# Weight and transpose prologue of the QKV phase reordered per k-tile; attention batch loop unrolled and FFN prefetch slots moved earlier

A Trainium2 kernel in raw Bass, reviewed for correctness before it was run.

## The reference

~~~python
import numpy as np
import jax
import jax.numpy as jnp
def _softmax(x, axis=-1):
    return jax.nn.softmax(x, axis=axis)
def _gelu(x):
    return jax.nn.gelu(x, approximate=True)
def _silu(x):
    return jax.nn.silu(x)
def _sigmoid(x):
    return jax.nn.sigmoid(x)
def _layernorm(x, axis=-1, eps=1e-05):
    m = jnp.mean(x, axis=axis, keepdims=True)
    v = jnp.var(x, axis=axis, keepdims=True)
    return (x - m) / jnp.sqrt(v + eps)
def _scatter_add(tgt, idx, src, axis=0):
    return tgt.at[idx].add(src)
def _segment_sum(src, seg, n):
    return jax.ops.segment_sum(src, seg, n)
kernel_name = 'mk_sandwich_d1_jaxref_r2_dba93c'
def setup_inputs(seed: int=0):
    np.random.seed(seed)
    _w = jnp.asarray
    def _L0_attn_setup():
        import math
        import jax, jax.numpy as jnp
        import numpy as np
        B, S, D, H = (2, 1024, 512, 16)
        HD = D // H
        key = jax.random.key(seed)
        k1, k2, k3 = jax.random.split(key, 3)
        h = jax.random.normal(k1, (B, S, D), dtype=jnp.float32)
        Wqvk = jax.random.normal(k2, (D, 3 * D), dtype=jnp.float32) * (1.0 / math.sqrt(D))
        Wo = jax.random.normal(k3, (D, D), dtype=jnp.float32) * (1.0 / math.sqrt(D))
        return {'h': h, 'Wqvk': Wqvk, 'Wo': Wo}
    _L0_attn_in = _L0_attn_setup()
    def _L0_ffn_setup():
        import jax, jax.numpy as jnp
        import numpy as np
        B, S, D_MODEL, D_FF = (4, 1024, 512, 2048)
        def _quantum_transform(hidden, theta, w_real, w_imag):
            imag = w_imag * jnp.sin(theta + hidden * 0.1)
            quantum_phase = jnp.cos(theta) * w_real + jnp.sin(theta) * w_imag
            return hidden + quantum_phase * imag * 0.1
        key = jax.random.key(seed)
        ks = jax.random.split(key, 8)
        return {'x': jax.random.normal(ks[0], (B, S, D_MODEL), dtype=jnp.float32), 'W1': jax.random.normal(ks[1], (D_MODEL, D_FF), dtype=jnp.float32) * (1.0 / np.sqrt(D_MODEL)), 'b1': jnp.zeros((D_FF,), dtype=jnp.float32), 'quantum_phases': jax.random.normal(ks[2], (D_FF,), dtype=jnp.float32) * (2.0 * np.pi), 'quantum_weights_real': jax.random.normal(ks[3], (D_FF,), dtype=jnp.float32) * 0.1, 'quantum_weights_imag': jax.random.normal(ks[4], (D_FF,), dtype=jnp.float32) * 0.1, 'W2': jax.random.normal(ks[5], (D_FF, D_MODEL), dtype=jnp.float32) * (1.0 / np.sqrt(D_FF)), 'b2': jnp.zeros((D_MODEL,), dtype=jnp.float32)}
    _L0_ffn_in = _L0_ffn_setup()
    _d = {'L0_attn_h': _L0_attn_in['h'], 'L0_attn_Wqvk': _L0_attn_in['Wqvk'], 'L0_attn_Wo': _L0_attn_in['Wo'], 'L0_ffn_W1': _L0_ffn_in['W1'], 'L0_ffn_b1': _L0_ffn_in['b1'], 'L0_ffn_quantum_phases': _L0_ffn_in['quantum_phases'], 'L0_ffn_quantum_weights_real': _L0_ffn_in['quantum_weights_real'], 'L0_ffn_quantum_weights_imag': _L0_ffn_in['quantum_weights_imag'], 'L0_ffn_W2': _L0_ffn_in['W2'], 'L0_ffn_b2': _L0_ffn_in['b2']}
    _x0 = _d['L0_attn_h']
    _d['L0_attn_h'] = jax.random.normal(jax.random.fold_in(jax.random.key(seed), 1), (8, 1024, 512), dtype=_x0.dtype)
    del _x0
    return _d
def reference(L0_attn_h, L0_attn_Wqvk, L0_attn_Wo, L0_ffn_W1, L0_ffn_b1, L0_ffn_quantum_phases, L0_ffn_quantum_weights_real, L0_ffn_quantum_weights_imag, L0_ffn_W2, L0_ffn_b2):
    def _L0_attn_ref(h, Wqvk, Wo):
        import math
        import jax, jax.numpy as jnp
        import numpy as np
        B, S, D, H = (2, 1024, 512, 16)
        HD = D // H
        b, s, d = h.shape
        qvk = (h @ Wqvk).reshape(b, s, 3, H, HD)
        q, v, k = (qvk[:, :, 0], qvk[:, :, 1], qvk[:, :, 2])
        scores = jnp.einsum('bshi,bthi->bsth', q, k)
        mask = jnp.where(jnp.arange(s)[None, :] > jnp.arange(s)[:, None], jnp.float32(-jnp.inf), jnp.float32(0.0))
        scores = scores + mask[None, :, :, None]
        scores = scores / math.sqrt(d)
        weights = jax.nn.softmax(scores, axis=2)
        wv = jnp.einsum('bsth,bthi->bshi', weights, v).reshape(b, s, d)
        return wv @ Wo
    def _L0_ffn_ref(x, W1, b1, quantum_phases, quantum_weights_real, quantum_weights_imag, W2, b2):
        import jax, jax.numpy as jnp
        import numpy as np
        B, S, D_MODEL, D_FF = (4, 1024, 512, 2048)
        def _quantum_transform(hidden, theta, w_real, w_imag):
            imag = w_imag * jnp.sin(theta + hidden * 0.1)
            quantum_phase = jnp.cos(theta) * w_real + jnp.sin(theta) * w_imag
            return hidden + quantum_phase * imag * 0.1
        hidden = jnp.einsum('bsd,df->bsf', x, W1) + b1
        q = _quantum_transform(hidden, quantum_phases, quantum_weights_real, quantum_weights_imag)
        act = jax.nn.relu(q)
        return jnp.einsum('bsf,fd->bsd', act, W2) + b2
    x = L0_attn_h
    x = x + _layernorm(_L0_attn_ref(_layernorm(x, axis=-1), L0_attn_Wqvk, L0_attn_Wo), axis=-1)
    x = x + _layernorm(_L0_ffn_ref(_layernorm(x, axis=-1), L0_ffn_W1, L0_ffn_b1, L0_ffn_quantum_phases, L0_ffn_quantum_weights_real, L0_ffn_quantum_weights_imag, L0_ffn_W2, L0_ffn_b2), axis=-1)
    return x
_drawn_inputs = setup_inputs
def setup_inputs(seed=0):
    import zlib
    import numpy as np
    out = dict(_drawn_inputs(seed))
    spreads = {'L0_ffn_b1': (0.0, 0.1), 'L0_ffn_b2': (0.0, 0.1)}
    factors = {'L0_ffn_quantum_phases': 8.0,
     'L0_ffn_quantum_weights_real': 39.4,
     'L0_ffn_quantum_weights_imag': 8.0}
    for name, (base, spread) in spreads.items():
        noise = np.random.default_rng([zlib.crc32(name.encode()), seed]).standard_normal(out[name].shape)
        drawn = base * np.exp(spread * noise) if base else spread * noise
        out[name] = jnp.asarray(drawn.astype(out[name].dtype))
    for name, factor in factors.items():
        out[name] = (out[name] * factor).astype(out[name].dtype)
    return out
~~~

## The kernel before

This version passed the check below.

Parts that the change does not touch are left out, as marked.

~~~python
import math
from contextlib import ExitStack
from dataclasses import dataclass
import concourse.bass as bass
from concourse import mybir
F32 = mybir.dt.float32
F32R = mybir.dt.float32r
BF16 = mybir.dt.bfloat16
F16 = mybir.dt.float16
I32 = mybir.dt.int32
ALU = mybir.AluOpType
ACT = mybir.ActivationFunctionType
AX_X = mybir.AxisListType.X
P = 128
BATCH, SEQ, D = 8, 1024, 512
HEADS, HD = 16, 32
FF = 2048
CH = 512
TPC = CH // P
KT = D // P
NF = FF // P
SLOPE = 0.1
CPB = SEQ // CH
NCH = BATCH * CPB
HPG = P // HD
GROUPS = HEADS // HPG
EPS = 1e-5
VP = 2
VF = HD + 1
VH = VP * VF
VROW = HEADS * VH
START = 1
MASKED = -1e30
PASSES = ((0, 0), (0, 1), (1, 0))
XS, WS, QS = 32.0, 4096.0, 2.0 ** -14
EXPONENT = 0x7F800000
TINY = 2.0 ** -60
# ... lines 38 to 46 left out
PIECES_W = 9
LIMIT = {0: 0, 1: 1, 2: 1, 3: 1, 4: 1, 5: 2, 6: 2, 7: 2, 8: 2}
MAX_AT_OUTPUT = [(2 + n // 2, (3, 9)[n % 2]) for n in range(PIECES_W)]
SPLIT_AT_OUTPUT = [(8, 3), (8, 9), (9, 3), (9, 9)] + [(n, 3) for n in range(10, 15)]
JOBS = {at: job for job, at in enumerate(MAX_AT_OUTPUT + SPLIT_AT_OUTPUT)}
SCALE_CHUNK = 7
VEC_CHUNK = 2
# ... lines 54 to 69 left out
QT = SEQ // P
QC = 256
TQ = QC // P
NC = SEQ // QC
STEPS = [(c, j) for c in range(NC) for j in range(TQ * (c + 1))]
NS = len(STEPS)
SPLIT_OF = [sum(1 for cc, jj in STEPS[:k] if jj >= TQ * cc or jj % 2) for k in range(NS)]
SPLITS = SPLIT_OF[-1] + 1
LAST_OF_C = [max(k for k, (c, _j) in enumerate(STEPS) if c == cc) for cc in range(NC)]
UNITS = GROUPS
# ... lines 80 to 87 left out
LAG = 6
TURN_AT = [k + LAG + 2 for k in LAST_OF_C]
PIECES = score_pieces()
NEXT_AT = dict(enumerate((1, 2, 2, 2, 1, 3, 1, 3, 2, 3, 1, 3, 2, 2, 1, 2, 1), 3))
OWN_AT = {0: 2, 1: 2, 2: 2}
MAX_EARLY_AT, MAX_LATE_AT = 12, 3
V_FREE_AT = LAG + 1
Q_FREE_AT = LAST_OF_C[CH // QC - 1] + 1
K_FREE_AT = max(k for k, (_c, j) in enumerate(STEPS) if j < TPC) + 1
WO_AT = list(range(10, 10 + 8 * QT, 8))
WO_AT_LAST = [10, 15, 20, 21, 25, 26, 28, 29]
OWN_BANK = {3: 0, 4: 1, 5: 2, 6: 3}
WO_STATS, WO_OUT, WO_STORE = 2, 6, 7
LAST_OUT, LAST_STORE = 3, 4
ROOT_STEPS = 8
ROOT_AT = {(2, 1): (0,), (3, 0): (1,), (3, 1): (2,), (4, 0): (3,), (4, 1): (4,), (5, 0): (5,), (5, 1): (6,), (6, 0): (7,)}
ROOT_BITS, ROOT_NEAR, ROOT_GAIN = 0x5F1FFFF9, 2.38924456, 0.703952253
assert all(TURN_AT[t // TQ] < at < 2 * NS + TURN_AT[t // TQ] for t, at in enumerate(WO_AT))
TAIL = WO_AT_LAST[-1] + LAST_STORE + 1 - NS
assert sum(NEXT_AT.values()) + sum(OWN_AT.values()) == len(PIECES)
FIRST_OF_SECOND = next(m for m, (i, _half, _heads, _n) in enumerate(PIECES) if i >= TPC)
assert sum(n for k, n in NEXT_AT.items() if k < MAX_EARLY_AT) >= FIRST_OF_SECOND
SECOND_HALF_AT = LAST_OF_C[CH // QC - 1] + 1
AHEAD = [("piece", m) for m in range(len(PIECES))] + [("max", 0), ("max", 1)]
KQ = 3 * HD
KM = KQ + 2
MS = 2.0 ** 14
class Feed:
    def __init__(self, nc, ctx):
        def sb(name, shape, dt=F32):
            return ctx.enter_context(nc.sbuf_tensor("s_" + name, shape, dt))
        def sem(name):
            return ctx.enter_context(nc.semaphore("s_" + name))
# ... lines 121 to 162 left out
class Units:
    def __init__(self, nc, ctx):
        def sb(name, shape, dt=F32):
            return ctx.enter_context(nc.sbuf_tensor("u_" + name, shape, dt))
        def sem(name):
            return ctx.enter_context(nc.semaphore("u_" + name))
# ... lines 169 to 231 left out
def qkv_phase(nc, x, w_qvk, w_o, w1, w2, vectors, weights, units, qk_parts, v_parts):
    MM = 12
    QK = 8
    BANKS = 6
    STAGE = 4
    FIRST_PIECES = (3, 3, 3, 3, 3, 3, 3, 3, 4, 4, 4, 4)
    LOAD_CHUNK = 10
    SLOTS = 3
    PEELED = 7
    QKV_SCALED, ANGLES = KT + 6, KT + 17
    SCALED = ANGLES + 9 + 4
    TWO_PI = 2 * math.pi
    PI_IN = 3.1415925
    ROUND = 1.5 * 2 ** 23
# ... lines 246 to 248 left out
    ROOM = 1 / 256
    SCHED = [("mm", m) for m in range(6)] + [("tr", 0), ("mm", 6), ("tr", 1), ("mm", 7), ("tr", 2), ("mm", 8),
                                             ("tr", 3), ("mm", 9), ("mm", 10), ("mm", 11)]
    ctx = ExitStack()
    with ctx:
        def sb(name, shape, dt=F32):
            return ctx.enter_context(nc.sbuf_tensor(name, shape, dt))
        def sem(name):
            return ctx.enter_context(nc.semaphore("q_" + name))
# ... lines 258 to 287 left out
        pt = ctx.enter_context(nc.psum_tensor("q_pt", [P, 2, CH], F32))
        pm = ctx.enter_context(nc.psum_tensor("q_pm", [P, BANKS, CH], F32))
# ... lines 290 to 295 left out
        ve_done, rstd_done = sem("ve_done"), sem("rstd_done")
        tr_done, tr_hi, tr_lo = sem("tr_done"), sem("tr_hi"), sem("tr_lo")
        mm_done, out_hi, out_lo = sem("mm_done"), sem("out_hi"), sem("out_lo")
        stored = [sem(f"stored{n}") for n in range(STAGE)]
# ... lines 300 to 321 left out
        with nc.Block() as block:
            @block.sync
            def _(sp):
# ... lines 325 to 407 left out
                load(1, 1)
                with sp.Fori(0, BATCH - PEELED) as i:
                    for e in range(2):
                        sp.wait_ge(tr_done, KT * (2 * i + e) + KT)
                        load(2 * i + e + 2, e)
                        store(i, e)
                for job in range(SLOTS):
                    load_piece(job)
                for i in range(BATCH - PEELED, BATCH):
                    for e in range(2):
                        if i < BATCH - 1:
                            sp.wait_ge(tr_done, KT * (2 * i + e) + KT)
                            load(2 * i + e + 2, e)
# ... lines 421 to 432 left out
            def _(pool):
# ... lines 434 to 461 left out
                pool.wait_ge(units.const, 8)
                with pool.Fori(0, BATCH - 1) as i:
                    for e in range(2):
                        rstd_of(2 * i + e + 1, 1 - e)
                rstd_of(NCH - 1, 1)
            @block.vector
            def _(dve):
# ... lines 469 to 489 left out
                def transposed_lo(n, e, k, src):
                    dve.wait_ge(tr_hi, KT * n + k + 1)
                    dve.scalar_tensor_tensor(xT[:, e, 1, k, :], src, XS, xT[:, e, 0, k, :], ALU.mult, ALU.subtract
                                             ).then_inc(tr_lo, 1)
                def chunk(i, e, last):
                    n = 2 * i + e
                    if not last:
                        ln_stats(n + 1, 1 - e, i + 1 + e)
                    for kind, m in SCHED:
# ... lines 499 to 505 left out
                        if m < QK:
                            dve.scalar_tensor_tensor(stage[:, m % STAGE, 1], pm[:, m % BANKS, :], QS,
                                                     stage[:, m % STAGE, 0], ALU.mult, ALU.subtract
                                                     ).then_inc(out_lo, 1)
                        else:
                            t = m - QK
                            dve.scalar_tensor_tensor(vstage[:, t, :, 1, 0:HD],
                                                     pm[:, m % BANKS, :].rearrange("p (h f) -> p h f", f=HD), QS,
                                                     vstage[:, t, :, 0, 0:HD], ALU.mult, ALU.subtract
                                                     ).then_inc(out_lo, 1)
# ... lines 516 to 606 left out
                        coefficients()
                    if n == SCALE_CHUNK and m == 1:
                        largest_of_all()
                    if n == SCALE_CHUNK and m == 9:
                        scales()
                    job = job_at(n, m)
                    if job in (0, PIECES_W):
                        centre(job)
                    if job is not None and job < PIECES_W:
                        largest(job)
                    job = job_at(n, m - 1)
                    if job is not None and job >= PIECES_W:
                        piece_low(job)
                dve.sem_inc(out_lo, MM)
                ln_stats(0, 0, 1)
                ln_apply(0, 0)
                for k in range(KT):
                    transposed_lo(0, 0, k, pm[:, k, :])
                for k in range(KT):
                    dve.wait_ge(w_loaded[k], 16)
                    then(dve.tensor_reduce(amax[:, k:k + 1], raw[:, k, :], AX_X, ALU.max, apply_absolute_value=True))
                power_of_two_steps(dve, then, amax[:, :], top[:, :], (top_turned, 1), pt[0:1, 0, 0:P], top_row[:, :],
                                   (top_spread, 1), pt[:, 1, 0:1], q_pow2[:, :], q_scale[:, :])
                for k in range(KT):
                    dve.wait_ge(w_hi, k + 1)
                    dve.scalar_tensor_tensor(w[:, 1, k, :], raw[:, k, :], q_scale[:, :], w[:, 0, k, :], ALU.mult,
                                             ALU.subtract).then_inc(w_lo, 1)
                dve.wait_ge(vec_turned, 1)
                then(dve.tensor_copy(weights.vec[:, :, :].rearrange("p v f -> p (v f)"), pt[:, 0, P:P + 4 * NF]))
                with dve.Fori(0, BATCH - PEELED) as i:
                    for e in range(2):
                        chunk(i, e, False)
                for n in range(NCH - 2 * PEELED, NCH):
                    chunk(n // 2, n % 2, n == NCH - 1)
            @block.scalar
            def _(act):
                def transposed_hi(n, e, k, src):
                    act.wait_ge(tr_done, KT * n + k + 1)
                    act.activation(xT[:, e, 0, k, :], src, ACT.Identity, scale=XS).then_inc(tr_hi, 1)
                def chunk(i, e, last):
                    n = 2 * i + e
                    for kind, m in SCHED:
# ... lines 649 to 653 left out
                        if m < QK:
                            act.wait_ge(stored[m % STAGE], 16 * (2 * n + m // STAGE) + START)
                            act.activation(stage[:, m % STAGE, 0], pm[:, m % BANKS, :], ACT.Identity, scale=QS
                                           ).then_inc(out_hi, 1)
                        else:
                            if m == QK:
                                act.wait_ge(v_stored, 16 * n + START)
                            act.activation(vstage[:, m - QK, :, 0, 0:HD],
                                           pm[:, m % BANKS, :].rearrange("p (h f) -> p h f", f=HD), ACT.Identity,
                                           scale=QS).then_inc(out_hi, 1)
                        if isinstance(n, int):
# ... lines 665 to 684 left out
                for k in range(KT):
                    transposed_hi(0, 0, k, pm[:, k, :])
                act.wait_ge(vec_step, QKV_SCALED)
                for k in range(KT):
                    act.activation(w[:, 0, k, :], raw[:, k, :], ACT.Identity, scale=q_scale[:, :]).then_inc(w_hi, 1)
                with act.Fori(0, BATCH - PEELED) as i:
                    for e in range(2):
                        chunk(i, e, False)
# ... lines 693 to 695 left out
            def _(pe):
# ... lines 697 to 701 left out
                    last.then_inc(tr_done, 1)
                def product(e, m, k, a, b, **flags):
                    if m < QK:
                        col = m * P if m < GROUPS else 2 * D + (m - GROUPS) * P
                        lhs, rhs = w[:, a, k, col:col + P], xT[:, e, b, k, :]
                    else:
                        lhs, rhs = xT[:, e, b, k, (m - QK) * P:(m - QK + 1) * P], w[:, a, k, D:2 * D]
                    return pe.matmul(pm[:, m % BANKS, :], lhs, rhs, **flags)
                def output(i, n, e, m):
                    pe.wait_ge(out_lo, MM * n + m - BANKS + 1 + MM)
                    if m == 0:
                        pe.wait_ge(tr_lo, KT * n + KT)
                    terms = [(k, a, b) for k in range(KT) for a, b in PASSES]
                    for j, (k, a, b) in enumerate(terms):
                        last = product(e, m, k, a, b, start=(j == 0), stop=(j == len(terms) - 1))
                    last.then_inc(mm_done, 1)
                def first_outputs():
                    pe.wait_ge(tr_lo, KT)
                    for k in range(KT):
                        pe.wait_ge(w_lo, k + 1)
                        for m in range(BANKS):
                            for a, b in PASSES:
                                last = product(0, m, k, a, b, start=(k == 0 and (a, b) == PASSES[0]),
                                               stop=(k == KT - 1 and (a, b) == PASSES[-1]), skip_group_check=True)
                            if k == KT - 1:
                                last.then_inc(mm_done, 1)
                def first_item(at, what, piece):
                    if at == 0:
                        pe.wait_ge(units.const, 8)
                        pe.wait_ge(units.qk_loaded[0][0], 96)
                    if piece == FIRST_OF_SECOND and what == "piece":
                        pe.wait_ge(units.qk_loaded[0][1], 96)
                    if at >= 2:
                        pe.wait_ge(units.released, at - 1)
                    if what == "piece":
                        last = score_piece(pe, units, pt[:, at % 2], 0, piece)
                    else:
# ... lines 739 to 744 left out
                def chunk(i, e, first, last):
                    n = 2 * i + e
                    for kind, m in SCHED:
                        if kind == "tr":
                            if not last:
                                pe.wait_ge(tr_lo, KT * (n + 1) + m - 1)
                                transposes(n + 1, 1 - e, m, pt[:, m % 2, :])
                            continue
# ... lines 753 to 758 left out
                for k in range(KT):
                    transposes(0, 0, k, pm[:, k, :])
                pe.wait_ge(vec_step, KT + 1)
                pe.wait_ge(const, 5)
# ... lines 763 to 813 left out
    def at(self, u, k):
        return [(n, what, unit, m) for n, (uu, kk, what, unit, m) in enumerate(self.work) if (uu, kk) == (u, k)]
FIRST, MIDDLE, LAST, DRAIN = Stage(False, True, True), Stage(True, True, True), Stage(True, True, False), \
    Stage(True, False, False)
def work_before(i, stage):
    if stage is FIRST:
        return len(AHEAD)
    n = len(AHEAD) + len(FIRST.work) - len(MIDDLE.work)
    if stage is DRAIN:
        n += len(LAST.work) - len(MIDDLE.work)
    return n + len(MIDDLE.work) * i
assert len(MIDDLE.work) % 2 == 0
def wait(engine, sem, count):
    if not (isinstance(count, int) and count <= 0):
        engine.wait_ge(sem, count)
def attention_phase(nc, x, weights, units, feed, qk_parts, v_parts, x1, b2):
    PR, HR, YR = 10, 10, TPC
    FEED_LOAD, FEED_STATS, FEED_SCALE = 2, 14, 18
    LIFT = 8 * math.log(2)
    CONST = 1
    ctx = ExitStack()
    with ctx:
        def sb(name, shape, dt=F32):
            return ctx.enter_context(nc.sbuf_tensor("a_" + name, shape, dt))
        def ps(name, shape):
            return ctx.enter_context(nc.psum_tensor("a_" + name, shape, F32))
        def sem(name):
            return ctx.enter_context(nc.semaphore("a_" + name))
        wo, exp_scale, eps = weights.wo, weights.exp_scale, weights.wo_eps
        qp, kp, vt, xr = units.qp, units.kp, units.vt, units.xr
        ident, identb, mask_k = units.ident, units.identb, units.mask_k
        prob = sb("prob", [P, PR, HPG, QC])
        prob_hi = sb("prob_hi", [P, HR, HPG, QC], F16)
        prob_lo = sb("prob_lo", [P, HR, HPG, QC], F16)
        lift = sb("lift", [P, 1])
# ... lines 849 to 872 left out
            if stage_of_tile is DRAIN and t in OWN_BANK:
                bank = OWN_BANK[t]
                return pst[:, bank // 2, bank % 2 * 2:bank % 2 * 2 + 2, :].rearrange("p h q -> p (h q)")
            return pwo[:, :]
        def in_last(stage, u, k, slot):
            return (stage is LAST and (u, k) == (UNITS - 1, slot)) or (stage is DRAIN and k == slot - NS)
        with nc.Block() as block:
            def first_query(k):
                c, j = STEPS[k]
                return P * max(0, j - TQ * c)
            def halves_at(k):
                c, j = STEPS[k]
                if j >= TQ * c:
                    return 1
                return 2 * (j % 2)
            def turned_group(g, batch_parity):
                return GROUPS if g == 0 and batch_parity else g
            def run_all(engine, run):
                run(0, FIRST, 0)
                with engine.Fori(0, BATCH // 2 - 1) as pair:
                    run(2 * pair + 1, MIDDLE, 1)
                    run(2 * pair + 2, MIDDLE, 0)
                run(BATCH - 1, LAST, 1)
                run(BATCH, DRAIN, 0)
            @block.sync
            def _(sp):
                x1_v = x1.rearrange("b (t p) d -> b t p d", p=P)
                def run(i, stage, parity):
                    for u, k in stage.slots:
                        v = UNITS * i + u
                        if k == 0 and stage.this and (u < UNITS - 1 or stage.after) and not (stage is FIRST and u == 0):
                            sp.wait_ge(st_done, NS * v)
                            load_qk(sp, units, qk_parts, i, u + 1, 1, True)
                            load_qk(sp, units, qk_parts, i, u + 1, 1, False)
                        if k == V_FREE_AT and stage.this and (u < UNITS - 1 or stage.after) and \
                                not (stage is FIRST and u == 0):
                            sp.wait_ge(pv_done, NS * v)
                            load_v(sp, units, v_parts, i, u + 1)
                        if k == Q_FREE_AT and stage.this and (u < UNITS - 2 or stage.after):
# ... lines 912 to 918 left out
                        for b, t in stored:
# ... lines 920 to 923 left out
                            elif stage is not DRAIN:
                                load_x(sp, units, x_v, i + b + 1, t + 2 - QT)
                        if in_last(stage, u, k, FEED_LOAD):
                            for s in y_stored:
                                sp.wait_ge(s, 16 * QT // YR)
                            load_rows(sp, feed, x1[2:BATCH + 2].rearrange("b (c t p) d -> (b c) p t d", p=P, t=TPC), 0, 0)
                            for n in range(KT):
                                sp.dma_start(feed.w1[:, :, n, :], weights.parts[n][:, :, 0:FF // 4]
                                             ).then_inc(feed.w1_loaded, 16)
                            sp.dma_start(feed.w2[:, :, :, :], weights.parts[KT].rearrange("p a (k d) -> p a k d", d=D)
                                         ).then_inc(feed.w2_loaded, 16)
                            sp.dma_start(feed.b2s[:, :], b2.rearrange("(o d) -> o d", o=1).broadcast_to([P, D])
                                         ).then_inc(feed.b2_loaded, 16)
                        for at, what, unit, half in stage.at(u, k):
                            if what == "max":
                                sp.wait_ge(released, work_before(i, stage) + at + 1)
                                store_max(sp, units, unit % 2, half)
                run_all(sp, run)
            @block.tensor
            def _(pe):
                def shared(i, at, before, what, unit, m, stage):
                    bank = (work_before(0, stage) + at) % 2
                    wait(pe, released, before + at - 1)
                    if what == "piece":
                        b = unit % 2
                        if m in (0, FIRST_OF_SECOND):
                            pe.wait_ge(qk_loaded[b][int(m > 0)], 96 * (2 * i + unit // 2 + 1))
                        last = score_piece(pe, units, pw[:, bank], b, m)
                    elif what == "max":
                        if m == 0:
                            early = next(n for n, it in enumerate(stage.work)
                                         if it[2:] == ("piece", unit, FIRST_OF_SECOND - 1))
                            pe.wait_ge(released, before + early + 1)
                        else:
                            pe.wait_ge(max_ready, UNITS * i + unit + 1)
# ... lines 959 to 964 left out
                def project(i, before, b, t, g, stage, parity):
                    n = QT * (i + b) + t
                    if g == 0 and stage is DRAIN and t in OWN_BANK:
                        pe.wait_ge(exp_done, NS * UNITS * BATCH)
                    elif g == 0 and stage is DRAIN and t > max(OWN_BANK):
                        wait(pe, y_done, n + min(OWN_BANK) - t)
# ... lines 971 to 1022 left out
                PARTS = 2 + TQ
                def run(i, stage, parity):
                    before = work_before(i, stage)
                    for u, k in stage.slots:
                        e = stage.earlier(u, k, LAG)
                        items = stage.at(u, k)
                        for part in range(PARTS):
                            if part < 2 and stage.this:
                                scores(i, u, k, range(part * HPG // 2, (part + 1) * HPG // 2))
                            if part >= 2 and e:
                                weigh(i, *e, part - 2)
                            for at, what, unit, m in (items[part:part + 1] if part < PARTS - 1 else items[part:]):
                                shared(i, at, before, what, unit, m, stage)
                        for part in range(2):
                            for b, t in stage.tiles(u, k, part):
                                for g in range(2 * part, 2 * part + 2):
                                    project(i, before, b, t, g, stage, parity)
                run_all(pe, run)
            @block.scalar
            def _(act):
                def exponentials(i, u, k):
                    v, off = UNITS * i + u, first_query(k)
                    wait(act, lo_done, SPLITS * (v + (k - PR) // NS) + SPLIT_OF[(k - PR) % NS] + 1)
                    act.wait_ge(st_done, NS * v + k + 1)
                    act.activation(prob[:, k % PR, :, off:QC], pst[:, k % 2, :, off:QC], ACT.Exp, scale=exp_scale,
                                   bias=lift[:, :]).then_inc(exp_done, 1)
                def high(i, u, k):
                    v, off, steps = UNITS * i + u, first_query(k), halves_at(k)
                    if not steps:
                        return
                    first = k - steps + 1
                    act.wait_ge(exp_done, NS * v + k + 1)
                    wait(act, pv_done, NS * v + k - HR + 1)
                    act.activation(prob_hi[:, first % HR:first % HR + steps, :, off:QC],
                                   prob[:, first % PR:first % PR + steps, :, off:QC], ACT.Copy).then_inc(hi_done, 1)
                def run(i, stage, parity):
                    for u, k in stage.slots:
                        if stage.this:
                            exponentials(i, u, k)
                        e = stage.earlier(u, k, 1)
                        if e:
                            high(i, *e)
                act.wait_ge(const, CONST)
                run_all(act, run)
            @block.vector
            def _(dve):
                def maxima(i, at, before, what, unit, m, bank):
                    dve.wait_ge(work_done, before + at + 1)
                    if what == "piece":
                        piece_maximum(dve, units, pw[:, bank], m, before + at + 1)
                    else:
                        v = UNITS * i + unit
                        wait(dve, nm_stored[m], 32 * v)
                        negative_maxima(dve, units, pw[:, bank], v, m)
                def normalise(i, u, c):
                    n = NC * (UNITS * i + u) + c
                    sums = acc[:, 0:TQ * HPG * VF].rearrange("p (t h f) -> p t h f", t=TQ, f=VF)
                    dve.wait_ge(pv_done, NS * (UNITS * i + u) + LAST_OF_C[c] + 1)
                    dve.reciprocal(rden[:, :, :], sums[:, :, :, HD]).then_inc(rden_done, 1)
                    dve.wait_ge(rden_done, n + 1)
                    dve.tensor_tensor(o[:, c % 2].rearrange("p t (h f) -> p t h f", f=HD), sums[:, :, :, 0:HD],
# ... lines 1084 to 1138 left out
                def shared(i, at, before, what, unit, m, stage, parity):
# ... lines 1140 to 1142 left out
                    else:
                        maxima(i, at, before, what, unit, m, bank)
                def run(i, stage, parity):
                    before = work_before(i, stage)
                    for u, k in stage.slots:
# ... lines 1148 to 1153 left out
                        for at, what, unit, m in stage.at(u, k):
                            shared(i, at, before, what, unit, m, stage, parity)
                        e = stage.earlier(u, k, LAG)
                        if e and e[1] in LAST_OF_C:
                            normalise(i, e[0], STEPS[e[1]][0])
                        roots(i, stage, u, k, 1)
                        for b, t in stage.tiles(u, k, WO_OUT):
                            if not stage.last_batch(b):
                                wo_out(i + b, t, stage)
                        for b, t in stage.tiles(u, k, LAST_OUT):
                            if stage.last_batch(b):
                                wo_out(i + b, t, stage)
                        if in_last(stage, u, k, FEED_STATS):
                            dve.wait_ge(feed.x_loaded[0], 16)
                            row_statistics(dve, feed, 0, 1, feed.xin[:, 0])
                        if in_last(stage, u, k, FEED_SCALE):
                            scale_rows(dve, feed, 0, 1, feed.work, feed.xin[:, 0], feed.normed)
                run_all(dve, run)
            @block.gpsimd
            def _(pool):
                def low(i, u, k):
                    v, off, steps = UNITS * i + u, first_query(k), halves_at(k)
                    if not steps:
                        return
                    first = k - steps + 1
                    pool.wait_ge(hi_done, SPLITS * v + SPLIT_OF[k] + 1)
                    pool.tensor_tensor(prob_lo[:, first % HR:first % HR + steps, :, off:QC],
                                       prob[:, first % PR:first % PR + steps, :, off:QC],
                                       prob_hi[:, first % HR:first % HR + steps, :, off:QC], ALU.subtract
                                       ).then_inc(lo_done, 1)
                def run(i, stage, parity):
                    for u, k in stage.slots:
                        e = stage.earlier(u, k, 1)
                        if e:
                            low(i, *e)
                        if in_last(stage, u, k, FEED_STATS + 1):
                            deviations(pool, feed, 0, 1)
                pool.memset(feed.half[:, :], -0.5).then_inc(feed.const, 1)
                pool.memset(feed.eps[:, :, :], EPS).then_inc(feed.const, 1)
                pool.wait_ge(feed.const, 2)
                pool.memset(lift[:, :], LIFT).then_inc(const, 1)
                run_all(pool, run)
def ffn_phase(nc, x1, weights, units, feed, out):
    TURN = 6.283185
    ROUND = 1.5 * 2 ** 23
    HB = 4
    AR = 2
    LAG = 2
    QF = NF // 4
    READ_AT, POST_AT = 2, (3, 5)
    STATS_AT, APPLY_AT = 7, 9
    TR_AT = {11: 0, 12: 1, 13: 2, 14: 3}
    PLACES = [place for f in range(NF) for place in [("hidden", f)] + ([("turn", TR_AT[f])] if f in TR_AT else [])]
    assert len(PLACES) % HB == 0
    ctx = ExitStack()
    with ctx:
        def sb(name, shape, dt=F32):
            return ctx.enter_context(nc.sbuf_tensor("f_" + name, shape, dt))
        def sem(name):
            return ctx.enter_context(nc.semaphore("f_" + name))
# ... lines 1214 to 1224 left out
        ph = ctx.enter_context(nc.psum_tensor("f_ph", [P, HB, CH], F32))
        py = ctx.enter_context(nc.psum_tensor("f_py", [P, TPC, D], F32))
# ... lines 1227 to 1230 left out
        stats_done, mv_done, ve_done, rstd_done = feed.stats_done, feed.mv_done, feed.ve_done, feed.rstd_done
        normed, tr_done, tr_hi, tr_lo = feed.normed, sem("tr_done"), sem("tr_hi"), sem("tr_lo")
        h_done, arg_done, whole_done, frac_done = sem("h_done"), sem("arg_done"), sem("whole_done"), sem("frac_done")
        sin_done, q_done, relu_done, act_hi, act_lo = (sem(n) for n in ("sin_done", "q_done", "relu_done", "act_hi",
                                                                        "act_lo"))
        w2_used, w2_done, y_read, y_normed, y_final, y_stored = (sem(n) for n in ("w2_used", "w2_done", "y_read", "y_normed", "y_final",
                                                                         "y_stored"))
        x1_v = x1[2:BATCH + 2].rearrange("b (c t p) d -> (b c) p t d", p=P, t=TPC)
        out_v = out.rearrange("b (c t p) d -> (b c) p t d", p=P, t=TPC)
        def w1_of(a, k, f):
# ... lines 1241 to 1249 left out
        def wait_for_bank(pe, n, what, number):
# ... lines 1251 to 1257 left out
            else:
                pe.wait_ge(tr_lo, KT * (m + 1) + which + 1)
        with nc.Block() as block:
            @block.sync
            def _(sp):
# ... lines 1263 to 1279 left out
                for s in feed.x1_stored:
                    sp.wait_ge(s, 16 * BATCH * QT // TPC)
                load(1, 1)
                for g in range(2, 4):
                    load_w1(g)
                    load_w2(g)
                with sp.Fori(0, BATCH - 1) as i:
                    for e in range(2):
                        finish(2 * i + e)
# ... lines 1289 to 1295 left out
            def _(pool):
                def rstd_of(number, which):
                    deviations(pool, feed, number, which)
                rstd_of(1, 1)
                with pool.Fori(1, NCH - 1) as n:
                    rstd_of(2 * n, 0)
                    rstd_of(2 * n + 1, 1)
# ... lines 1303 to 1312 left out
            def _(dve):
# ... lines 1314 to 1317 left out
                def transposed_lo(n, e, k):
                    dve.wait_ge(tr_hi, KT * n + k + 1)
                    dve.scalar_tensor_tensor(xT[:, e, 1, k, :], ph[:, bank_of("turn", k) if not is_first(n) else k, :],
                                             XS, xT[:, e, 0, k, :], ALU.mult, ALU.subtract).then_inc(tr_lo, 1)
                def post_read(n):
                    dve.wait_ge(tr_done, KT * min(n + 2, NCH) if isinstance(n, int) else KT * (n + 2))
# ... lines 1324 to 1356 left out
                def chunk(i, e, first, last):
                    n = 2 * i + e
                    number = 2 * n
                    for f in range(NF):
                        F = NF * n + f
# ... lines 1362 to 1402 left out
                chunk(0, 1, False, False)
                with dve.Fori(1, BATCH - 1) as i:
                    for e in range(2):
                        chunk(i, e, False, False)
                for e in range(2):
                    chunk(BATCH - 1, e, False, e == 1)
                activate_lo(NF * NCH - 1, (NF - 1) % 2, (NF - 1) % AR)
                dve.wait_ge(y_stored, 16 * (NCH - 1) + START)
                last_rows(NCH - 1, 1)
            @block.scalar
            def _(act):
# ... lines 1414 to 1429 left out
                def chunk(i, e, first, last):
                    n = 2 * i + e
                    for f in range(NF):
                        F = NF * n + f
# ... lines 1434 to 1450 left out
                chunk(0, 1, False, False)
                with act.Fori(1, BATCH - 1) as i:
                    for e in range(2):
                        chunk(i, e, False, False)
                for e in range(2):
                    chunk(BATCH - 1, e, False, e == 1)
                activate(NCH - 1, NF - 1, NF * NCH - 1, (NF - 1) % 2, (NF - 1) % AR)
            @block.tensor
            def _(pe):
# ... lines 1460 to 1470 left out
                def hidden(i, n, e, f, first):
                    wait_for_bank(pe, n, "hidden", f)
                    if f == 0 and not is_first(n):
                        pe.wait_ge(tr_lo, KT * n + KT)
                    if first and f % QF == 0:
                        pe.wait_ge(w1_loaded[f // QF], 16 * KT)
                    terms = [(k, a, b) for k in range(KT) for a, b in PASSES]
                    for j, (k, a, b) in enumerate(terms):
                        if f == 0 and is_first(n) and (a, b) == PASSES[0]:
                            pe.wait_ge(tr_lo, k + 1)
                        last = pe.matmul(ph[:, bank_of("hidden", f), :], w1_of(a, k, f), xT[:, e, b, k, :],
                                         start=(j == 0), stop=(j == len(terms) - 1))
# ... lines 1483 to 1520 left out
                chunk(0, 1, False, False)
                with pe.Fori(1, BATCH - 1) as i:
                    for e in range(2):
                        chunk(i, e, False, False)
                for e in range(2):
                    chunk(BATCH - 1, e, False, e == 1)
                last_outputs(NCH - 1)
def layer(nc, x, w_qvk, w_o, w1, b1, phases, w_real, w_imag, w2, b2, out):
    qk_parts = nc.dram_tensor("qk_parts", [BATCH, 2 * GROUPS, 2, P, SEQ], F16, kind="Internal").ap()
    v_parts = nc.dram_tensor("v_parts", [BATCH, SEQ, VROW], F16, kind="Internal").ap()
    x1 = nc.dram_tensor("x1", [BATCH + 2, SEQ, D], F32, kind="Internal").ap()
    parts = nc.dram_tensor("w_parts", [2 * KT, P, 2, FF], F16, kind="Internal").ap()
    tops = nc.dram_tensor("w_tops", [P, 3], F32, kind="Internal").ap()
    ctx = ExitStack()
    with ctx:
        def sb(name, shape, dt=F32):
            return ctx.enter_context(nc.sbuf_tensor("w_" + name, shape, dt))
# ... lines 1538 to 1545 left out
_INS = ["L0_attn_h", "L0_attn_Wqvk", "L0_attn_Wo", "L0_ffn_W1", "L0_ffn_b1", "L0_ffn_quantum_phases",
        "L0_ffn_quantum_weights_real", "L0_ffn_quantum_weights_imag", "L0_ffn_W2", "L0_ffn_b2"]
_OUTS = [((BATCH, SEQ, D), "float32")]
def kernel(**inputs):
    import numpy as _np
    import concourse.bacc as _bacc
    from concourse import mybir as _mybir
    from concourse.bass_utils import run_bass_kernel_spmd as _run
    nc = _bacc.Bacc("TRN2", target_bir_lowering=False, num_devices=1)
    arrays, args = {}, []
    for name in _INS:
        a = _np.ascontiguousarray(inputs[name])
        arrays[f"in_{name}_dram"] = a
        args.append(nc.dram_tensor(f"in_{name}_dram", a.shape, _mybir.dt.from_np(a.dtype), kind="ExternalInput").ap())
    for i, (shape, dtype) in enumerate(_OUTS):
        dt = _mybir.dt.from_np(_np.dtype(dtype))
        args.append(nc.dram_tensor(f"out_{i}_dram", shape, dt, kind="ExternalOutput").ap())
# ... lines 1563 to 1567 left out
~~~

## The change

The QKV prologue should reach its first products sooner. The low halves of the first chunk's transposed rows are now made k-tile by k-tile beside the low halves of the weights, so the tensor engine can start on k-tile 0 while later k-tiles are still being split. The attention phase unrolls its middle batches in Python instead of using a hardware loop. It also loads, measures and scales the FFN's first rows earlier in the last unit.

~~~diff
--- before.py
+++ after.py
@@ -620,15 +620,14 @@
                 dve.sem_inc(out_lo, MM)
                 ln_stats(0, 0, 1)
                 ln_apply(0, 0)
                 for k in range(KT):
-                    transposed_lo(0, 0, k, pm[:, k, :])
-                for k in range(KT):
                     dve.wait_ge(w_loaded[k], 16)
                     then(dve.tensor_reduce(amax[:, k:k + 1], raw[:, k, :], AX_X, ALU.max, apply_absolute_value=True))
                 power_of_two_steps(dve, then, amax[:, :], top[:, :], (top_turned, 1), pt[0:1, 0, 0:P], top_row[:, :],
                                    (top_spread, 1), pt[:, 1, 0:1], q_pow2[:, :], q_scale[:, :])
                 for k in range(KT):
+                    transposed_lo(0, 0, k, pm[:, k, :])
                     dve.wait_ge(w_hi, k + 1)
                     dve.scalar_tensor_tensor(w[:, 1, k, :], raw[:, k, :], q_scale[:, :], w[:, 0, k, :], ALU.mult,
                                              ALU.subtract).then_inc(w_lo, 1)
                 dve.wait_ge(vec_turned, 1)
@@ -715,10 +714,10 @@
                     for j, (k, a, b) in enumerate(terms):
                         last = product(e, m, k, a, b, start=(j == 0), stop=(j == len(terms) - 1))
                     last.then_inc(mm_done, 1)
                 def first_outputs():
-                    pe.wait_ge(tr_lo, KT)
                     for k in range(KT):
+                        pe.wait_ge(tr_lo, k + 1)
                         pe.wait_ge(w_lo, k + 1)
                         for m in range(BANKS):
                             for a, b in PASSES:
                                 last = product(0, m, k, a, b, start=(k == 0 and (a, b) == PASSES[0]),
@@ -827,9 +826,9 @@
     if not (isinstance(count, int) and count <= 0):
         engine.wait_ge(sem, count)
 def attention_phase(nc, x, weights, units, feed, qk_parts, v_parts, x1, b2):
     PR, HR, YR = 10, 10, TPC
-    FEED_LOAD, FEED_STATS, FEED_SCALE = 2, 14, 18
+    FEED_LOAD, FEED_STATS, FEED_SCALE = 0, 6, 14
     LIFT = 8 * math.log(2)
     CONST = 1
     ctx = ExitStack()
     with ctx:
@@ -886,13 +885,12 @@
                     return 1
                 return 2 * (j % 2)
             def turned_group(g, batch_parity):
                 return GROUPS if g == 0 and batch_parity else g
-            def run_all(engine, run):
+            def run_all(run):
                 run(0, FIRST, 0)
-                with engine.Fori(0, BATCH // 2 - 1) as pair:
-                    run(2 * pair + 1, MIDDLE, 1)
-                    run(2 * pair + 2, MIDDLE, 0)
+                for i in range(1, BATCH - 1):
+                    run(i, MIDDLE, i % 2)
                 run(BATCH - 1, LAST, 1)
                 run(BATCH, DRAIN, 0)
             @block.sync
             def _(sp):
@@ -937,9 +935,9 @@
                         for at, what, unit, half in stage.at(u, k):
                             if what == "max":
                                 sp.wait_ge(released, work_before(i, stage) + at + 1)
                                 store_max(sp, units, unit % 2, half)
-                run_all(sp, run)
+                run_all(run)
             @block.tensor
             def _(pe):
                 def shared(i, at, before, what, unit, m, stage):
                     bank = (work_before(0, stage) + at) % 2
@@ -1036,9 +1034,9 @@
                         for part in range(2):
                             for b, t in stage.tiles(u, k, part):
                                 for g in range(2 * part, 2 * part + 2):
                                     project(i, before, b, t, g, stage, parity)
-                run_all(pe, run)
+                run_all(run)
             @block.scalar
             def _(act):
                 def exponentials(i, u, k):
                     v, off = UNITS * i + u, first_query(k)
@@ -1062,9 +1060,9 @@
                         e = stage.earlier(u, k, 1)
                         if e:
                             high(i, *e)
                 act.wait_ge(const, CONST)
-                run_all(act, run)
+                run_all(run)
             @block.vector
             def _(dve):
                 def maxima(i, at, before, what, unit, m, bank):
                     dve.wait_ge(work_done, before + at + 1)
@@ -1167,9 +1165,9 @@
                             dve.wait_ge(feed.x_loaded[0], 16)
                             row_statistics(dve, feed, 0, 1, feed.xin[:, 0])
                         if in_last(stage, u, k, FEED_SCALE):
                             scale_rows(dve, feed, 0, 1, feed.work, feed.xin[:, 0], feed.normed)
-                run_all(dve, run)
+                run_all(run)
             @block.gpsimd
             def _(pool):
                 def low(i, u, k):
                     v, off, steps = UNITS * i + u, first_query(k), halves_at(k)
@@ -1191,9 +1189,9 @@
                 pool.memset(feed.half[:, :], -0.5).then_inc(feed.const, 1)
                 pool.memset(feed.eps[:, :, :], EPS).then_inc(feed.const, 1)
                 pool.wait_ge(feed.const, 2)
                 pool.memset(lift[:, :], LIFT).then_inc(const, 1)
-                run_all(pool, run)
+                run_all(run)
 def ffn_phase(nc, x1, weights, units, feed, out):
     TURN = 6.283185
     ROUND = 1.5 * 2 ** 23
     HB = 4
~~~

## The check

The check is the build for the chip, then a run in the instruction-level simulator with its race detector on. The run must end, and the outputs must be finite and agree with the reference within bounds. The ways it can end:

A. it passes
B. a data race: two accesses to the same memory (SBUF, PSUM or DRAM) that nothing orders, a PSUM bank conflict among them
C. a semaphore race: a wait that different increments can meet, or an increment or clear that is not ordered with a wait and can change what the wait sees
D. deadlock or hang: instructions wait on each other for ever, whether the build finds the cycle, the simulator stops, or the run times out
E. NaN or inf turns up in an output or on the way
F. wrong values: finite, but they differ from the reference by more than the check allows
G. a read of memory that was never written or still holds another tile's data, or an access out of bounds
H. the build refuses the kernel: no space, an operand or instruction that the hardware rules do not allow, or a check of the builder such as low-precision accumulation
I. the chip stops the program with an error

## The review, before the run

**PSUM banks of `pm` in the QKV prologue (least trusted).** `pm` has `BANKS = 6` banks and is used twice here.
- First, `transposes(0, 0, k, pm[:, k, :])` puts the four transposed k-tiles in banks 0 to 3. ACT reads them in `transposed_hi` and DVE in `transposed_lo(0, 0, k, pm[:, k, :])`.
- Then `first_outputs` accumulates outputs m = 0..5 in `pm[:, m % BANKS, :]`. For every m its first matmul at k = 0 has `start=True`, so iteration k = 0 overwrites all six banks.

In the old code `pe.wait_ge(tr_lo, KT)` did two jobs. It made `xT` ready, and it proved that DVE had finished reading banks 0 to 3. The new `pe.wait_ge(tr_lo, k + 1)` still covers the operand `xT[:, 0, b, k, :]`. At k = 0 it only proves that bank 0 has been read.

The other wait, `w_lo >= 1`, does not help. DVE's order is now `transposed_lo(0)`, weight low 0 (`w_lo` = 1), `transposed_lo(1)`, weight low 1, and so on. PE is released by `w_lo` = 1 before DVE has issued its reads of banks 1, 2 and 3. Nothing shown in `first_outputs` makes PE wait for those reads, and DVE has no wait that holds back PE's writes.

Rough times after `w_lo` = 1:
- PE spends three 512-column matmuls per bank, about 0.65 µs warm or 1.3 µs cold, using the gap in the Trainium skill (TensorE: Matmul & The Clock Gate). It enters bank 1 at 0.65/1.3 µs, bank 2 at 1.3/2.6 µs and bank 3 at 1.9/3.8 µs.
- DVE reads bank 1 for about 0.66 µs, then spends about 1.66 µs on a 1536-column weight row. It reaches bank 2 near 2.3 µs and bank 3 near 4.6 µs.

Bank 3 is overwritten before its read at either clock, and bank 2 when warm. The low half of `xT` would then be computed from partial products. The accesses are unordered whatever the timing, so a race detector has PE write against DVE read on one bank. The Trainium skill (PSUM — Partial Sum Buffer) also treats such an overlap as a bank collision.

**ACT reads of the same banks.** All four `transposed_hi` precede the `w_hi` activations on ACT. `w_lo >= 1` follows `w_hi >= 1`, so these reads are covered.

**Deadlock in the prologue.** `transposed_lo(0, 0, k)` waits for `tr_hi >= k + 1`, which ACT gives before it waits on `QKV_SCALED`. The `vec_step` increments from `then(...)` keep their number and order. `power_of_two_steps` uses `pt`, not `pm`. No cycle.

**Semaphore counts.** `tr_lo` still gets four increments in the prologue and `w_lo` four, so the later wait `tr_lo >= KT * n + KT` is unchanged.

**Unrolled attention loop.** `range(1, BATCH - 1)` gives i = 1..6 with parity `i % 2`: odd 1, even 0. This matches `2 * pair + 1` with parity 1 and `2 * pair + 2` with parity 0. All five callers use `run_all(run)`. `work_before(i, MIDDLE)` accepts a plain integer. Waits such as `NS * v` reach the same values as before.

**FEED slots.** NS = 20, so slots 0, 6, 7 and 14 all fall in LAST, unit 3, in the order load, statistics, deviations, scale. The load's wait, `16 * QT // YR` = 32 per `y_stored`, covers batch 0 only, which finished long before. SP issues it at slot 0 with no dependence on DVE's slot 6. The feed buffers' allocation is left out, but the earlier slots suggest no aliasing. Small residual doubt.

**Numerics and shapes.** No operand, dtype or scale changed. The only route to bad values is the bank overwrite above, which a race detector should meet first.

A 3%, B 91%, C 1%, D 1%, E 0.5%, F 2%, G 0.5%, H 0.5%, I 0.5%

Forecast: B

## The result

The version failed with a data race.

~~~text
PsumBankConflict: PSUM bank conflict (core 0): PE WRITE(q_pm) and the earlier DVE READ(q_pm) both use PSUM bank 3, partitions 0-31, and nothing orders them: the earlier instruction is DVE instruction #26 and engine PE is only synchronized with DVE instructions through #25. Two engines may not access one 2048-byte PSUM bank within the same 32-partition quadrant at the same time, reads included and whether or not their bytes overlap (here partitions 0-127 on DVE and 0-127 on PE): the bank is one single-ported RAM per partition and the hardware does not arbitrate. On trn2 the NEFF runs to completion and NRT reports TRAINIUM_NC_ERROR_TYPE_PSUM_COLLISION (NRT_EXEC_COMPLETED_WITH_ERR, code 1004), a colliding read can return corrupted data and a colliding Activation or DVE write is mostly dropped; measured for every pairing of a PE write, an Activation read or write and a DVE read or write in one block, clean across quadrants and across banks. Order the two with a semaphore wait, or put them on different banks. (neuron-cc's scheduler fences such pairs, in a pass concourse does not run; Tile serializes the accesses to each PSUM bank.)
Prior Instruction I-603 : DVE TensorScalarPtr wait:S[q_tr_hi]>=2 out=[dt.float16@q_xT_set+2560:[[8192, 128], [1, 512]]] in=[dt.float32@q_pm_set+512:[[3072, 128], [1, 512]], 32, dt.float16@q_xT_set+512:[[8192, 128], [1, 512]]] op0=AluOpType.mult reverse0=False op1=AluOpType.subtract reverse1=False apply_transpose=False is_tensor_scalar_addr=False is_scalar_tensor_tensor=True is_tensor_tensor_scan=False negate_second_output=False  update:S[q_tr_lo]++1
Current Instruction I-2323 :  PE Matmult out=[dt.float32@q_pm_set+512:[[3072, 128], [1, 512]]] in=[dt.float16@q_xT_set:[[8192, 128], [1, 512]], dt.float16@q_w_set+128:[[12288, 128], [1, 128]]] start_tensor_calc=True stop_tensor_calc=False tile_size=(128, 128) tile_position=(0, 0) 
~~~

## The repair

A later version passed the same check. Against the failing version:

~~~diff
--- before.py
+++ after.py
@@ -615,24 +615,25 @@
                     if job is not None and job < PIECES_W:
                         largest(job)
                     job = job_at(n, m - 1)
                     if job is not None and job >= PIECES_W:
                         piece_low(job)
                 dve.sem_inc(out_lo, MM)
                 ln_stats(0, 0, 1)
                 ln_apply(0, 0)
                 for k in range(KT):
+                    transposed_lo(0, 0, k, pm[:, k, :])
+                for k in range(KT):
                     dve.wait_ge(w_loaded[k], 16)
                     then(dve.tensor_reduce(amax[:, k:k + 1], raw[:, k, :], AX_X, ALU.max, apply_absolute_value=True))
                 power_of_two_steps(dve, then, amax[:, :], top[:, :], (top_turned, 1), pt[0:1, 0, 0:P], top_row[:, :],
                                    (top_spread, 1), pt[:, 1, 0:1], q_pow2[:, :], q_scale[:, :])
                 for k in range(KT):
-                    transposed_lo(0, 0, k, pm[:, k, :])
                     dve.wait_ge(w_hi, k + 1)
                     dve.scalar_tensor_tensor(w[:, 1, k, :], raw[:, k, :], q_scale[:, :], w[:, 0, k, :], ALU.mult,
                                              ALU.subtract).then_inc(w_lo, 1)
                 dve.wait_ge(vec_turned, 1)
                 then(dve.tensor_copy(weights.vec[:, :, :].rearrange("p v f -> p (v f)"), pt[:, 0, P:P + 4 * NF]))
                 with dve.Fori(0, BATCH - PEELED) as i:
                     for e in range(2):
                         chunk(i, e, False)
                 for n in range(NCH - 2 * PEELED, NCH):
@@ -709,20 +710,20 @@
                 def output(i, n, e, m):
                     pe.wait_ge(out_lo, MM * n + m - BANKS + 1 + MM)
                     if m == 0:
                         pe.wait_ge(tr_lo, KT * n + KT)
                     terms = [(k, a, b) for k in range(KT) for a, b in PASSES]
                     for j, (k, a, b) in enumerate(terms):
                         last = product(e, m, k, a, b, start=(j == 0), stop=(j == len(terms) - 1))
                     last.then_inc(mm_done, 1)
                 def first_outputs():
+                    pe.wait_ge(tr_lo, KT)
                     for k in range(KT):
-                        pe.wait_ge(tr_lo, k + 1)
                         pe.wait_ge(w_lo, k + 1)
                         for m in range(BANKS):
                             for a, b in PASSES:
                                 last = product(0, m, k, a, b, start=(k == 0 and (a, b) == PASSES[0]),
                                                stop=(k == KT - 1 and (a, b) == PASSES[-1]), skip_group_check=True)
                             if k == KT - 1:
                                 last.then_inc(mm_done, 1)
                 def first_item(at, what, piece):
                     if at == 0:
@@ -821,19 +822,19 @@
     if stage is DRAIN:
         n += len(LAST.work) - len(MIDDLE.work)
     return n + len(MIDDLE.work) * i
 assert len(MIDDLE.work) % 2 == 0
 def wait(engine, sem, count):
     if not (isinstance(count, int) and count <= 0):
         engine.wait_ge(sem, count)
 def attention_phase(nc, x, weights, units, feed, qk_parts, v_parts, x1, b2):
     PR, HR, YR = 10, 10, TPC
-    FEED_LOAD, FEED_STATS, FEED_SCALE = 0, 6, 14
+    FEED_LOAD, FEED_STATS, FEED_SCALE = 2, 14, 18
     LIFT = 8 * math.log(2)
     CONST = 1
     ctx = ExitStack()
     with ctx:
         def sb(name, shape, dt=F32):
             return ctx.enter_context(nc.sbuf_tensor("a_" + name, shape, dt))
         def ps(name, shape):
             return ctx.enter_context(nc.psum_tensor("a_" + name, shape, F32))
         def sem(name):
~~~

## Which parts matter

Each of these was run through the same check:

- only the part of the repair at lines 624 to 624 (from `dve.wait_ge(w_loaded[k], 16)`) of the failing version: failed with a data race, as before
- only the part of the repair at lines 629 to 629 (from `transposed_lo(0, 0, k, pm[:, k, :])`) of the failing version: deadlocked ("DeadlockException: Deadlock detected! / simulate(): machine quiescent with 19 timeline(s) still parked — deadlock: /   core 0 I-1596: parked on SemWait { wait: SyncWait { sync_type: semaphore, id: 136, ant_name: Some("q_mm_done"), wait_mode: sem_ge_imm, wait_value: Some(1), wait_reg: None }, receive_overhead_ns: 4 }")
- only the part of the repair at lines 718 to 719 (from `for k in range(KT):`) of the failing version: passed the check
- only the part of the repair at lines 830 to 830 (from `FEED_LOAD, FEED_STATS, FEED_SCALE = 0, 6, 14`) of the failing version: failed with a data race, as before

## Why

**The fault.** The first chunk's transposed rows and the first six outputs share `pm`. DVE reads `pm[:, k, :]` for k = 0..3 in `transposed_lo(0, 0, k, pm[:, k, :])`. `first_outputs` then writes `pm[:, m % BANKS, :]` for m = 0..5, already at k = 0, with `start` set on the first pass.

The old `pe.wait_ge(tr_lo, KT)` made the operand ready and also proved that all four reads of `pm` were over. The change replaced it with `pe.wait_ge(tr_lo, k + 1)` inside the k loop. That still guards the operand `xT[:, e, b, k, :]`, but not the output banks, which are indexed by m.

DVE's new order is transpose low 0, weight low 0 (`w_lo` = 1), transpose low 1, weight low 1, and so on. At k = 0, PE has `tr_lo >= 1` and `w_lo >= 1`. It then runs through m = 0..5 with no further wait in the lines of the loop. The next waits, for 2, come after all six banks have been written.

**The message.**
- The DVE instruction waits for `q_tr_hi` >= 2, which is `KT * n + k + 1` with n = 0, k = 1. It reads `q_pm_set+512`, which is `pm[:, 1, :]`.
- The PE matmul writes the same offset. Its stationary operand is `q_w_set+128` (column 128, so m = 1, k = 0, a = 0), and its moving operand is `q_xT_set` (k = 0, b = 0). Start is true, so it is the first matmul of m = 1.
- "through #25" fits `w_lo >= 1`. The weight split of k = 0 comes directly before the transpose low half of k = 1, which is #26.
- PSUM bank 3 is `pm` bank 1 if `pt`, allocated first, holds banks 0 and 1.

**The repair, by the runs of its parts.**
- Lines 718 to 719, which restore `pe.wait_ge(tr_lo, KT)` before the loop, pass alone. DVE's order stays interleaved, yet four increments of `tr_lo` mean that all four reads have completed before PE writes any bank. This cures the fault; it does not merely silence the check.
- Line 624 alone fails as before. It adds an early set of reads, but the ones inside the weight loop remain, and PE still does not wait for all of them.
- Line 629 alone takes the reads away without putting them back. In code order, DVE's prologue now gives no `tr_lo`, and its first chunk comes after. PE, in `first_outputs`, waits at k = 0 for `tr_lo >= 1`, and its `mm_done` increments lie behind that wait. The tool shows a wait for `q_mm_done` >= 1 parked; it does not name that engine.
- The `FEED_*` line alone fails as before, and the passing part keeps 0, 6, 14. It has nothing to do with the fault.
- The unrolled batch loop stays in the passing version, so it is not involved.

Moving the DVE reads back is not needed for correctness. With the interleaved order and the full wait, PE starts only after the fourth transpose low half, which follows the weight low half of k = 2. The full repair puts those reads ahead of the weight work.

A per-bank wait at k = 0, such as `tr_lo >= m + 1` for m below `KT`, might keep some of the early start (not run).

**Not settled.** The report names one bank. `pm` banks 2 and 3 lack order by the same reading, but no run shows them. Whether values would have come out wrong is not shown either.

## On a chip

Yes, by the code; no run on a chip is shown, and whether the two accesses would overlap in time is not measured. The Trainium skill (PSUM — Partial Sum Buffer) says that two engines on one bank and quadrant at once raise a collision error, that the run still completes, with status 1004, and that colliding reads mostly return wrong data. Even without an overlap in time, a PE write that lands before the DVE read would make the low half of `xT` from partial products; this rests on the code, and no run shows it.

## The review in hindsight

The review was right, and it named the pair that the tool reported. The deciding step was to see that "In the old code `pe.wait_ge(tr_lo, KT)` did two jobs", and then to ask what the weaker wait still proves: "At k = 0 it only proves that bank 0 has been read." It also closed the other wait in the loop, `w_lo`, by writing out DVE's new instruction order. That is the same boundary as the tool's #25 against #26.

Its timing estimate, "Bank 3 is overwritten before its read at either clock, and bank 2 when warm", is not confirmed. The report concerns `pm` bank 1, and the tool lists the DVE read there as the earlier access. The review said that the verdict did not depend on the timing, so this cost nothing. Its "bank 3" is an index into `pm`, not the tool's PSUM bank 3.

It held a small doubt about the `FEED_*` slots. The run that kept 0, 6, 14 and restored only the PE wait passed, so the doubt is closed for this check.

## What to carry to other kernels

When a wait for a full count is split into per-step waits, list everything the old wait guarded: the operand being read and also the buffer about to be overwritten. If the reads are indexed by k and the writes by m, a wait on k + 1 may not cover all the banks that m visits in the same step. Then write out the producer engine's new instruction order and see how far each remaining wait reaches into it.
